# A change to a kernel

A Trainium2 kernel in Tile for eight cores. Each change is traced through the code before it is run; then its result is given, and at the end why.

## The inputs

From the reference program:

~~~python
kernel_name = 'mk_xattn_ffn_d1_seqx_r2_6a3d5d'
~~~

The reference program's inputs, by name, type and shape, before any split over the cores:

~~~text
x: bfloat16 [2, 2048, 512]
ctx_1024: bfloat16 [2, 128, 512]
L0_xattn_Wq: bfloat16 [512, 512]
L0_xattn_Wk: bfloat16 [512, 512]
L0_xattn_Wv: bfloat16 [512, 512]
L0_xattn_Wo: bfloat16 [512, 512]
L0_xattn_gq: bfloat16 [32]
L0_xattn_bq: bfloat16 [32]
L0_xattn_gk: bfloat16 [32]
L0_xattn_bk: bfloat16 [32]
L0_ffn_Win: bfloat16 [512, 64]
L0_ffn_bin_: bfloat16 [64]
L0_ffn_W1: bfloat16 [64, 16]
L0_ffn_b1: bfloat16 [64, 16]
L0_ffn_W2: bfloat16 [64, 16]
L0_ffn_b2: bfloat16 [64]
L0_ffn_Wout: bfloat16 [64, 512]
L0_ffn_bout: bfloat16 [512]
~~~

## The kernel

This version passes the check below.

~~~python
import concourse.bass as bass
import concourse.tile as tile
from concourse import mybir
from concourse.libnrt import PhysicalAddress
from concourse.replica_groups import get_dma_mask_from_physical, logical_to_physical_core_id
BF = mybir.dt.bfloat16
F32 = mybir.dt.float32
ACT = mybir.ActivationFunctionType
ALU = mybir.AluOpType
AX = mybir.AxisListType
ENG = mybir.EngineType
D = 512
H = 16
HD = 32
KV = 128
M = 64
NT = 4
EPS = 1e-5
SCALE = 1.0 / float(HD) ** 0.5
BOUND = 30.0
ORDER = (
    "cT n10 consts cTe na0 k rl0 rx0 ke n11 na1 rl1 n30 rx1 kc ksq n31 xT0 xTe0 kv n12 kln gp kex fl xT1 q0 "
    "gpp n13 kn g4 qh0 na2 na3 xTe1 gc q1 rl2 rx2 qe0 tm kb gb c0 vv qe1 tme sq0 cb ec c1 nm2 vve fpp n32 vb "
    "v0 xT2 sq1 kt fpe fpw v1 xTe2 kte ln0 ex0 n33 xT3 sd ln1 q2 qn0 s0b s0a flp cs ex1 xTe3 qe2 flx wt c2 cse "
    "qn1 e0a wte q3 ww vx sq2 v2 qe3 av0a e0b r0a ln2 wwe s1b s1a sa0 av0b sa1 e1a o0a sae0 sa2 ex2 c3 r0b wwb "
    "sae1 qn2 o0b sq3 av1a sae2 oT0 wi1 r1a o1a wi0 v3 oTe0 e1b sg0 s2b s2a ln3 sc0 av1b fpc r1b e2b wo0 o1b "
    "oT1 fpool bn0 av2b r2b e2a oTe1 ba0 ex3 rsl0 av2a o2b x2e0 wo1 r2a qn3 o2a sg1 rsx0 sb0 st0 oT2 bn1 ba1 "
    "ste0 oTe2 s3b rsl1 x2e1 s3a wi2 h0 sc1 wo2 hh0 rsx1 e3b sg2 e3a sb1 bn2 st1 ste1 g0 av3b sc2 ba2 gT0 av3a "
    "x2e2 h1 r3b fi0a rsl2 r3a f0a fi0b o3b y0a rsx2 sb2 f0b wi3 o3a hh1 y0b oT3 st2 ste2 h2 g1 oTe3 hh2 wo3 "
    "bn3 fi1a gT1 f1a fi1b f1b ba3 y1a y1b rsl3 sa3 sg3 sae3 sc3 g2 rsx3 sb3 fi2a st3 x2e3 gT2 f2a ste3 fi2b "
    "f2b fi3b y2a h3 hh3 fi3a g3 y2b gT3 f3b f3a y3a y3b"
).split()
GROUPS = {"near": (1, 2, 3), "far": (4, 5, 6, 7)}
PIECES = [n for n in ORDER if n[0] == "y"]
ON_ACT = frozenset((
    "cTe ke xTe0 xTe1 qe1 oTe1 sb0 ste0 oTe2 x2e1 gT0 x2e2 y0a sb2 y0b oTe3 gT1 y1a y1b gT2 ste3 y2a y2b gT3 "
    "y3a"
).split())
ON_POOL = frozenset((
    "n32 n33 qn1 qn2 qn3"
).split())
ON_F32 = frozenset((
    "xTe3"
).split())
HALVED = ""
POST = "oT oTe wi wo bn x2e ba rsl rsx sg sc sb st ste h hh g gT fi f y".split()
HEAT = {"": 9, "cT": 5, "k": 4}
def swapped(r):
    return (r & 1) | ((r & 2) << 1) | ((r & 4) >> 1)
def input_shard_spec():
    return {
        "x": ("core_b", ("core_a", "hbm"), None),
        "ctx_1024": ("core_b", None, None),
        "L0_xattn_Wk": (None, ("core_a", "hbm")),
        "L0_xattn_Wv": (None, ("core_a", "hbm")),
    }
def kernel(tc, ins, outs):
    nc = tc.nc
    out = outs[0]
    x = ins["x"]
    ctx = ins["ctx_1024"]
    xt_view = x[:, :, :].rearrange("b (p t) d -> p (b t) d", t=NT)
    out_view = out[:, :, :].rearrange("b (r p t) d -> p (b r) t d", t=NT, p=128)
    from contextlib import ExitStack
    with ExitStack() as es:
        const = es.enter_context(tc.tile_pool(name="const", bufs=1))
        work = es.enter_context(tc.tile_pool(name="work", bufs=NT))
        ps_s = es.enter_context(tc.tile_pool(name="ps_s", bufs=2, space=bass.MemoryType.PSUM))
        ps = es.enter_context(tc.tile_pool(name="ps", bufs=4, space=bass.MemoryType.PSUM))
        recvs = [const.tile([128, 8, NT, D], BF, name=f"recv{i}") for i in range(2)]
        ysends = [const.tile([128, NT, D], BF, name=f"ysend{i}") for i in range(2)]
        knall = const.tile([128, 8, 128], BF, name="knall")
        vall = const.tile([128, 8, 128], BF, name="vall")
        wwall = const.tile([128, 8, M], BF, name="wwall")
        cc = es.enter_context(tc.collective(replica_groups=[list(range(8))],
                                         shared_outs=[r[:] for r in recvs] + [knall[:], vall[:], wwall[:]],
                                         sems=2 * len(PIECES) + 4))
        nc.scalar.preload_act_table_set("natural_log_exp_and_others")
        x_sb = const.tile([128, NT, D], BF, name="x_sb")
        c_sb = const.tile([128, D], BF, name="c_sb")
        wk = const.tile([128, 4, 128], BF, name="wk")
        wq = const.tile([128, 4, D], BF, name="wq")
        wv = const.tile([128, 4, 128], BF, name="wv")
        wo = const.tile([128, 4, D], BF, name="wo")
        win = const.tile([128, 4, M], BF, name="win")
        wout = const.tile([M + 1, D], BF, name="wout")
        gv = const.tile([HD, 3], BF, name="gv")
        fp = const.tile([M, 50], BF, name="fp")
        def wview(n):
            return ins[n][:, :].rearrange("(k p) n -> p k n", p=128)
        nc.sync.dma_start(x_sb[:, 0], xt_view[:, 0])
        nc.sync.dma_start(c_sb[:], ctx[0, :, :])
        nc.sync.dma_start(wk[:], ins["L0_xattn_Wk"][:, :].rearrange("(p k) n -> p k n", k=4))
        nc.sync.dma_start(x_sb[:, 1], xt_view[:, 1])
        for h in range(2):
            nc.sync.dma_start(wq[:, :, h * 256:(h + 1) * 256], wview("L0_xattn_Wq")[:, :, h * 256:(h + 1) * 256])
        nc.sync.dma_start(x_sb[:, 2], xt_view[:, 2])
        nc.sync.dma_start(x_sb[:, 3], xt_view[:, 3])
        for i, n in enumerate(("gq", "gk", "bq")):
            nc.sync.dma_start(gv[:, i:i + 1], ins["L0_xattn_" + n][:].unsqueeze(1))
        nc.sync.dma_start(wv[:], ins["L0_xattn_Wv"][:, :].rearrange("(p k) n -> p k n", k=4))
        ident = const.tile([128, 128], BF, name="ident")
        blk = const.tile([128, 4, HD], BF, name="blk")
        dup = const.tile([M, 2, M], BF, name="dup")
        eye2 = const.tile([128, M], BF, name="eye2")
        mean = const.tile([128, 128], BF, name="mean")
        epst = const.tile([128, 1], F32, name="epst")
        gT4 = const.tile([M + 1, NT, 128], BF, name="gT4")
        zeros = const.tile([128, 128], BF, name="zeros")
        nc.vector.memset(zeros[:], 0.0)
        nc.vector.memset(epst[:], EPS)
        nc.vector.memset(blk[:], 1.0 / HD)
        nc.vector.memset(mean[:], 1.0 / D)
        nc.vector.memset(gT4[M:M + 1, :, :], 1.0)
        with tc.manual_schedule(engines={ENG.Pool}):
            nc.gpsimd.memset(ident[:], 1.0)
            nc.gpsimd.affine_select(out=ident[:], in_=ident[:], pattern=[[-1, 128]], compare_op=ALU.is_equal,
                                    fill=0.0, base=0, channel_multiplier=1)
            nc.gpsimd.affine_select(out=blk[:], in_=blk[:], pattern=[[-HD, 4], [0, HD]], compare_op=ALU.is_ge,
                                    fill=0.0, base=0, channel_multiplier=1)
            nc.gpsimd.affine_select(out=blk[:], in_=blk[:], pattern=[[HD, 4], [0, HD]], compare_op=ALU.is_ge,
                                    fill=0.0, base=HD - 1, channel_multiplier=-1)
            nc.gpsimd.dma_start(fp[:, 0:16], ins["L0_ffn_W1"][:, :])
            nc.gpsimd.dma_start(fp[:, 16:32], ins["L0_ffn_b1"][:, :])
            nc.gpsimd.dma_start(fp[:, 32:48], ins["L0_ffn_W2"][:, :])
            nc.gpsimd.dma_start(fp[:, 48:49], ins["L0_ffn_bin_"][:].unsqueeze(1))
            nc.gpsimd.dma_start(fp[:, 49:50], ins["L0_ffn_b2"][:].unsqueeze(1))
            nc.gpsimd.tensor_copy(dup[:], ident[0:M, 0:M].unsqueeze(1).to_broadcast([M, 2, M]))
            nc.gpsimd.tensor_tensor(eye2[:], ident[:, 0:M], ident[:, M:2 * M], ALU.add)
        blk2 = blk[:].rearrange("p a b -> p (a b)")
        cen = const.tile([128, 128], BF, name="cen")
        one = const.tile([HD, 1], BF, name="one")
        nc.vector.memset(one[:], 1.0)
        warm = ps_s.tile([128, 2, 4, 128], F32, name="warm", tag="s")
        def heat(n):
            for _ in range(n):
                nc.tensor.matmul(warm[:, 0, 0, :], zeros[:], zeros[:],
                                 start=True, stop=True)
        rep = const.tile([HD, 4, HD], BF, name="rep")
        gp = const.tile([HD, 2], BF, name="gp")
        gsq = const.tile([HD, 2], F32, name="gsq")
        gfl = const.tile([HD, 2], BF, name="gfl")
        flag = const.tile([1, 1], mybir.dt.int32, name="flag")
        g4 = const.tile([128, 2], F32, name="g4")
        gc = const.tile([128, 128], BF, name="gc")
        tmat = const.tile([128, 128], BF, name="tmat")
        gbsel = const.tile([128, 4], BF, name="gbsel")
        cT = const.tile([128, 4, 128], BF, name="cT")
        kT = const.tile([128, 128], BF, name="kT")
        kn = const.tile([128, 128], BF, name="kn")
        vloc = const.tile([128, 128], BF, name="vloc")
        kt = const.tile([128, 4, 128], BF, name="kt")
        ec = const.tile([128, H], F32, name="ec")
        vx = const.tile([128, H, HD + 1], BF, name="vx")
        pf = const.tile([128, 25], F32, name="pf")
        bb = const.tile([128, 8], F32, name="bb")
        w1e = const.tile([128, 8, 128], BF, name="w1e")
        nb1e = const.tile([128, 8, 128], BF, name="nb1e")
        w2sel = const.tile([128, 8, 128], BF, name="w2sel")
        nc.vector.memset(w2sel[:], 0.0)
        wb = const.tile([M, 16], F32, name="wb")
        gcon = const.tile([M, 1], F32, name="gcon")
        winc = const.tile([128, 4, M], BF, name="winc")
        mv1 = const.tile([128, NT, 2], F32, name="mv1")
        rs1 = const.tile([128, NT, 1], F32, name="rs1")
        nm1 = const.tile([128, NT, 1], F32, name="nm1")
        sd1 = const.tile([128, NT, 1], F32, name="sd1")
        wchT = const.tile([128, 4, 128], BF, name="wchT")
        wwl = const.tile([128, M], BF, name="wwl")
        out_set = [0]
        P = {}
        S = {}
        def psum(n, shape, dt=F32):
            P[n] = ps.tile(shape, dt, name="p_" + n, tag="m")
            return P[n]
        def sbuf(n, t, shape, dt=BF):
            S[n + t] = work.tile(shape, dt, name=n)
            return S[n + t]
        def evac(n, dst, src):
            if n in ON_ACT:
                nc.scalar.copy(dst, src)
            else:
                nc.vector.tensor_copy(dst, src)
        def transposes(n, en, src, ks):
            mm = en in ON_ACT or en in ON_F32
            p = psum(n, [128, len(ks), 128], F32 if mm else BF)
            for z, k in enumerate(ks):
                blk_k = src[:, k, :] if n == "cT" else src[:, k * 128:(k + 1) * 128]
                if mm:
                    nc.tensor.matmul(p[:, z, :], blk_k, ident[:], start=True, stop=True)
                else:
                    nc.tensor.transpose(p[:, z, :], blk_k, ident[:])
        def proj_T(n, w, rhsT, dts):
            if n not in P:
                psum(n, [128, 4, 128])
            for dt in dts:
                for k in range(4):
                    nc.tensor.matmul(P[n][:, dt, :], w[:, k, dt * 128:(dt + 1) * 128], rhsT[:, k, :],
                                     start=(k == 0), stop=(k == 3))
        def rsqrt_eps(dst, tmp, var):
            nc.scalar.activation(tmp, var, ACT.Ln, bias=epst[0:var.shape[0], 0:1])
            nc.scalar.activation(dst, tmp, ACT.Exp, scale=-0.5)
        def consts():
            nc.vector.tensor_tensor(cen[:], ident[:], blk2, ALU.subtract)
            nc.vector.tensor_copy(rep[:], ident[0:HD, 0:HD].unsqueeze(1).to_broadcast([HD, 4, HD]))
        def gp_():
            nc.vector.tensor_tensor(gp[:, 0:1], gv[:, 0:1], gv[:, 1:2], ALU.mult)
            nc.vector.tensor_tensor(gp[:, 1:2], gv[:, 2:3], gv[:, 1:2], ALU.mult)
        def fl():
            nc.gpsimd.tensor_tensor(gsq[:], gp[:], gp[:], ALU.mult)
            nc.gpsimd.tensor_scalar(gfl[:], gsq[:], BOUND * BOUND / HD, None, ALU.is_gt)
        def flp():
            p = psum("flp", [1, 1])
            for z in range(2):
                nc.tensor.matmul(p[:], one[:], gfl[:, z:z + 1], start=(z == 0), stop=(z == 1))
        def flx():
            nc.vector.tensor_copy(flag[:], P["flp"][:])
        def gpp():
            nc.tensor.matmul(psum("gpp", [128, 2])[:], rep[:].rearrange("p a b -> p (a b)"), gp[:],
                             start=True, stop=True)
        def g4_():
            nc.vector.tensor_copy(g4[:], P["gpp"][:])
        def gc_():
            nc.vector.tensor_scalar(gc[:], cen[:], g4[:, 0:1], None, ALU.mult)
        def gb_():
            nc.vector.tensor_scalar(gbsel[:], blk[:, :, 0], g4[:, 1:2], float(HD), ALU.mult, ALU.mult)
        def tm():
            nc.tensor.matmul(psum("tm", [128, 128])[:], cen[:], gc[:], start=True, stop=True)
        def tme():
            nc.vector.tensor_copy(tmat[:], P["tm"][:])
        def cT_():
            transposes("cT", "cTe", c_sb[:].rearrange("s (p k) -> s k p", k=4), range(4))
        def cTe():
            evac("cTe", cT[:], P["cT"][:])
        def k_():
            p = psum("k", [128, 128])
            for k in range(4):
                nc.tensor.matmul(p[:], wk[:, k, :], cT[:, k, :], start=(k == 0), stop=(k == 3))
        def ke():
            evac("ke", kT[:], P["k"][:])
        def kc():
            nc.tensor.matmul(psum("kc", [128, 128])[:], cen[:], kT[:], start=True, stop=True)
        def ksq():
            nc.scalar.activation(sbuf("sq", "k", [128, 128])[:], P["kc"][:], ACT.Square)
        def kv():
            nc.tensor.matmul(psum("kv", [128, 128])[:], blk2, S["sqk"][:], start=True, stop=True)
        def kln():
            nc.scalar.activation(sbuf("lnv", "k", [128, 128], F32)[:], P["kv"][:], ACT.Ln, bias=epst[:, 0:1])
        def kex():
            nc.scalar.activation(sbuf("rr", "k", [128, 128])[:], S["lnvk"][:], ACT.Exp, scale=-0.5)
        def kn_():
            nc.vector.tensor_tensor(kn[:], P["kc"][:], S["rrk"][:], ALU.mult)
        def share(dst, src, sem):
            inc = cc.remote_dma_broadcast_einops(dst[:], src[:], remote_sem=sem, repeat="R p f -> S p R f")
            cc.wait_inc(sem, inc, acquire=[dst[:]])
        def kb():
            share(knall, kn, cc.sems[2 * len(PIECES) + 1])
            nc.gpsimd.memset(wo[0:1, 0, 0:1], 0.0)
            nc.sync.dma_start(wo[:], wview("L0_xattn_Wo"))
            nc.sync.dma_start(win[:], wview("L0_ffn_Win"))
            nc.sync.dma_start(wout[0:M, :], ins["L0_ffn_Wout"][:, :])
            nc.sync.dma_start(wout[M:M + 1, :], ins["L0_ffn_bout"][:].unsqueeze(0))
        def vb():
            share(vall, vloc, cc.sems[2 * len(PIECES) + 2])
        def kt_():
            nc.tensor.matmul(psum("kt", [128, 2, 2, 128])[:], tmat[:],
                             knall[:].rearrange("p (a r) k -> p a r k", a=2)[:, :, bass.ds(b_pe * 2, 2), :],
                             start=True, stop=True)
        def kte():
            evac("kte", kt[:].rearrange("p (a r) k -> p a r k", a=2), P["kt"][:])
        def cb():
            p = psum("cb", [128, H])
            for dt in range(4):
                nc.tensor.matmul(p[:, dt * 4:dt * 4 + 4], knall[:, bass.ds(b_pe * 2 + dt // 2 * 4 + dt % 2, 1), :].squeeze(1), gbsel[:],
                                 start=True, stop=True)
        def ec_():
            nc.scalar.activation(ec[:], P["cb"][:], ACT.Exp, scale=SCALE)
        def vv():
            p = psum("vv", [128, 128])
            for k in range(4):
                nc.tensor.matmul(p[:], cT[:, k, :], wv[:, k, :], start=(k == 0), stop=(k == 3))
        def vve():
            evac("vve", vloc[:], P["vv"][:])
        def vbatch():
            v_ = vall[:].rearrange("p (a r) (h d) -> p a (r h) d", a=2, d=HD)[:, :, bass.ds(b_dve * 8, 8), :]
            return vx[:].rearrange("p (a j) d -> p a j d", a=2)[:, :, :, 0:HD], v_
        def vx_():
            dst, v_ = vbatch()
            nc.vector.tensor_tensor(dst, v_, ec[:].rearrange("p (a j) -> p a j", a=2).unsqueeze(3).to_broadcast([128, 2, 8, HD]),
                                    ALU.mult)
            nc.vector.tensor_copy(vx[:, :, HD:HD + 1], ec[:].unsqueeze(2))
        def fpp():
            nc.tensor.matmul(psum("fpp", [128, 50])[:], dup[:].rearrange("p a b -> p (a b)"), fp[:],
                             start=True, stop=True)
        def fpe():
            p = P["fpp"]
            nc.vector.tensor_copy(pf[:, 24:25], p[:, 48:49])
            for jj in range(2):
                sl = slice(jj * M, (jj + 1) * M)
                nc.vector.tensor_copy(pf[sl, 0:24].rearrange("p (i j) -> p i j", i=3),
                                      p[sl, 0:48].rearrange("p (i j) -> p i j", i=3)[:, :, jj * 8:jj * 8 + 8])
        def fpw():
            nc.vector.scalar_tensor_tensor(bb[:], pf[:, 0:8], pf[:, 24:25], pf[:, 8:16], ALU.mult, ALU.add)
        def fpc():
            nc.vector.scalar_tensor_tensor(wb[:], fp[:, 0:16], pf[0:M, 24:25], fp[:, 16:32], ALU.mult, ALU.add)
            nc.vector.tensor_tensor(wb[:], wb[:], fp[:, 32:48], ALU.mult)
            nc.vector.tensor_reduce(gcon[:], wb[:], AX.X, ALU.add)
            nc.vector.tensor_tensor(gcon[:], gcon[:], fp[:, 49:50], ALU.add)
        def fpool():
            nc.gpsimd.tensor_copy(w1e[:], pf[:, 0:8].unsqueeze(2).to_broadcast([128, 8, 128]))
            nc.gpsimd.tensor_scalar(nb1e[:], bb[:].unsqueeze(2).to_broadcast([128, 8, 128]), -1.0, 0.0,
                                    ALU.mult, ALU.add)
            nc.gpsimd.tensor_tensor(w2sel[:, :, 0:M], eye2[:].unsqueeze(1).to_broadcast([128, 8, M]),
                                    pf[:, 16:24].unsqueeze(2).to_broadcast([128, 8, M]), ALU.mult)
        def cs_():
            p = psum("cs", [128, M])
            for k in range(4):
                nc.tensor.matmul(p[:], mean[:], win[:, k, :], start=(k == 0), stop=(k == 3))
        def cse():
            nc.vector.tensor_tensor(winc[:], win[:], P["cs"][:].unsqueeze(1).to_broadcast([128, 4, M]), ALU.subtract)
        def wt():
            transposes("wt", "wte", wo[:, bass.ds(pid_pe % 4, 1), :].squeeze(1), range(4))
        def wte():
            evac("wte", wchT[:], P["wt"][:])
        def ww():
            p = psum("ww", [128, M])
            for k in range(4):
                nc.tensor.matmul(p[:], wchT[:, k, :], winc[:, k, :], start=(k == 0), stop=(k == 3))
        def wwe():
            evac("wwe", wwl[:], P["ww"][:])
        def wwb():
            share(wwall, wwl, cc.sems[2 * len(PIECES) + 3])
        def sd():
            nc.gpsimd.tensor_scalar(sd1[:], mv1[:, :, 1:2], EPS, 0.0, ALU.add, ALU.add)
            nc.gpsimd.tensor_tensor(sd1[:], sd1[:], rs1[:], ALU.mult)
        def n1(t, i):
            nc.vector.bn_stats(sbuf("l1st", t, [128, 6], F32)[:], x_sb[:, i, :])
        def na(t, i):
            nc.vector.bn_aggr(mv1[:, i, :], S["l1st" + t][:])
        def rl(t, i):
            j = slice(i, NT if i == 2 else i + 1)
            nc.scalar.activation(rs1[:, j, :], mv1[:, j, 1:2], ACT.Ln, bias=epst[:, 0:1])
        def rx(t, i):
            j = slice(i, NT if i == 2 else i + 1)
            nc.scalar.activation(rs1[:, j, :], rs1[:, j, :], ACT.Exp, scale=-0.5)
        def nm(t, i):
            nc.gpsimd.tensor_tensor(nm1[:, 2:NT, :], mv1[:, 2:NT, 0:1], rs1[:, 2:NT, :], ALU.mult)
            nc.gpsimd.tensor_scalar(nm1[:, 2:NT, :], nm1[:, 2:NT, :], -1.0, 0.0, ALU.mult, ALU.add)
        def n3(t, i):
            xh = sbuf("xh", t, [128, D])
            if "n3" + t in ON_POOL:
                nc.gpsimd.tensor_scalar(xh[:], x_sb[:, i, :], rs1[:, i, :], nm1[:, i, :], ALU.mult, ALU.add)
            else:
                nc.vector.tensor_scalar(xh[:], x_sb[:, i, :], mv1[:, i, 0:1], rs1[:, i, :], ALU.subtract, ALU.mult)
        def xT(t, i):
            transposes("xT" + t, "xTe" + t, S["xh" + t], range(4))
        def xTe(t, i):
            evac("xTe" + t, sbuf("xT", t, [128, 4, 128])[:], P["xT" + t][:])
        def q(t, i):
            proj_T("q" + t, wq, S["xT" + t], range(2 if t == "0" else 4))
        def qh(t, i):
            proj_T("q" + t, wq, S["xT" + t], range(2, 4))
        def qe(t, i):
            evac("qe" + t, sbuf("qT", t, [128, 4, 128])[:], P["q" + t][:])
        def c(t, i):
            nc.tensor.matmul(psum("c" + t, [128, 4, 128])[:], cen[:], S["qT" + t][:], start=True, stop=True)
        def sq(t, i):
            nc.scalar.activation(sbuf("sq", t, [128, 4, 128])[:], P["c" + t][:], ACT.Square)
        def v(t, i):
            nc.tensor.matmul(psum("v" + t, [128, 4, 128])[:], blk2, S["sq" + t][:], start=True, stop=True)
        def ln(t, i):
            nc.scalar.activation(sbuf("lnv", t, [128, 4, 128], F32)[:], P["v" + t][:], ACT.Ln, bias=epst[:, 0:1])
        def ex(t, i):
            nc.scalar.activation(sbuf("rr", t, [128, 4, 128])[:], S["lnv" + t][:], ACT.Exp, scale=-0.5)
        def qn(t, i):
            e_ = nc.gpsimd if "qn" + t in ON_POOL else nc.vector
            e_.tensor_tensor(sbuf("qn", t, [128, 4, 128])[:], S["qT" + t][:], S["rr" + t][:], ALU.mult)
        def s(t, i, h):
            if h == "b":
                return
            ps4 = [ps_s.tile([128, 2, 4, 128], F32, name="p_s", tag="s") for _ in "ab"]
            P["s" + t + "a"], P["s" + t + "b"] = ps4
            for dt in range(4):
                for r in range(4):
                    nc.tensor.matmul(ps4[r // 2][:, r % 2, dt, :], kt[r * HD:(r + 1) * HD, dt, :],
                                     S["qn" + t][r * HD:(r + 1) * HD, dt, :], start=True, stop=True)
        def e(t, i, h):
            nc.scalar.activation(sbuf("pr" + h, t, [128, 2, 4, 128])[:], P["s" + t + h][:], ACT.Exp, scale=SCALE)
        def av(t, i, h):
            p = psum("av" + t + h, [128, 2, 4, HD + 1])
            for rr in range(2):
                r = "ab".index(h) * 2 + rr
                for dt in range(4):
                    nc.tensor.matmul(p[:, rr, dt, :], S["pr" + h + t][:, rr, dt, :], vx[:, dt * 4 + r, :],
                                     start=True, stop=True)
        def r(t, i, h):
            nc.vector.reciprocal(sbuf("rd" + h, t, [128, 2, 4, 1], F32)[:], P["av" + t + h][:, :, :, HD:HD + 1])
        def o(t, i, h):
            if "o" + t not in S:
                sbuf("o", t, [128, H, HD])
            ov = S["o" + t][:].rearrange("p (a r) d -> p r a d", r=4)
            r0 = "ab".index(h) * 2
            nc.vector.tensor_tensor(ov[:, r0:r0 + 2], P["av" + t + h][:, :, :, 0:HD],
                                    S["rd" + h + t][:].to_broadcast([128, 2, 4, HD]), ALU.mult)
        def half(h, n):
            return range(n) if h is None else range("ab".index(h) * n // 2, ("ab".index(h) + 1) * n // 2)
        def halved(t):
            return t in HALVED and not out_set[0]
        def cols(h):
            return slice(half(h, D)[0], half(h, D)[-1] + 1)
        def oT(t, i, h=None):
            n = t + (h or "")
            transposes("oT" + n, "oTe" + n, S["o" + t][:].rearrange("p h d -> p (h d)"), half(h, 4))
        def oTe(t, i, h=None):
            n = t + (h or "")
            evac("oTe" + n, sbuf("oT", n, [128, len(half(h, 4)), 128])[:], P["oT" + n][:])
        def wi(t, i, h=None):
            p = psum("wo" + t + (h or ""), [128, len(half(h, D))])
            nc.tensor.matmul(p[:], ident[:], x_sb[:, i, cols(h)], start=True, stop=False)
        def wo_(t, i, h=None):
            for k in range(4):
                oTk = S["oT" + t][:, k, :] if h is None else S["oT" + t + "ab"[k // 2]][:, k % 2, :]
                nc.tensor.matmul(P["wo" + t + (h or "")][:], oTk, wo[:, k, cols(h)], start=False, stop=(k == 3))
        def x2e(t, i, h=None):
            if "x2" + t not in S:
                sbuf("x2", t, [128, D])
            evac("x2e" + t + (h or ""), S["x2" + t][:, cols(h)], P["wo" + t + (h or "")][:])
        def bn(t, i, h=None):
            if "l2st" + t not in S:
                sbuf("l2st", t, [128, 2, 6], F32)
            nc.vector.bn_stats(S["l2st" + t][:, 1 if h == "b" else 0, :], P["wo" + t + (h or "")][:])
        def ba(t, i):
            st_ = S["l2st" + t][:, 0:2 if halved(t) else 1, :]
            nc.vector.bn_aggr(sbuf("mv", t, [128, 2], F32)[:], st_)
        def rsl(t, i):
            nc.scalar.activation(sbuf("rs", t, [128, 1], F32)[:], S["mv" + t][:, 1:2], ACT.Ln, bias=epst[:, 0:1])
        def rsx(t, i):
            nc.scalar.activation(S["rs" + t][:], S["rs" + t][:], ACT.Exp, scale=-0.5)
        def sa(t, i):
            p = psum("sa" + t, [128, M])
            for k in range(4):
                nc.tensor.matmul(p[:], S["xT" + t][:, k, :], winc[:, k, :], start=(k == 0), stop=(k == 3))
        def sae(t, i):
            nc.vector.tensor_scalar(sbuf("sae", t, [128, M], F32)[:], P["sa" + t][:], sd1[:, i, :], None, ALU.mult)
        def sg(t, i):
            p = psum("sg" + t, [128, M])
            for k in range(4):
                nc.tensor.matmul(p[:], S["oT" + t][:, k, :], wwall[:, k, :], start=(k == 0), stop=(k == 3))
        def sc(t, i):
            nc.vector.tensor_tensor(sbuf("sc", t, [128, M])[:], P["sg" + t][:], S["sae" + t][:], ALU.add)
        def sb(t, i):
            d = sbuf("sd", t, [128, 2, M])
            src = S["sc" + t][:].unsqueeze(1).to_broadcast([128, 2, M])
            if "sb" + t in ON_ACT:
                nc.scalar.activation(d[:], src, ACT.Copy, scale=S["rs" + t][:, 0:1])
            else:
                nc.vector.tensor_scalar(d[:], src, S["rs" + t][:, 0:1], None, ALU.mult)
        def st(t, i):
            nc.tensor.matmul(psum("st" + t, [128, 128])[:], S["sd" + t][:].rearrange("p a m -> p (a m)"),
                             ident[:], start=True, stop=True)
        def ste(t, i):
            evac("ste" + t, sbuf("sT", t, [128, 128])[:], P["st" + t][:])
        def h_(t, i, h=None):
            n = len(half(h, 8))
            j = slice(half(h, 8)[0], half(h, 8)[-1] + 1)
            nc.vector.tensor_tensor(sbuf("h", t + (h or ""), [128, n, 128])[:],
                                    S["sT" + t][:].unsqueeze(1).to_broadcast([128, n, 128]), w1e[:, j, :], ALU.mult)
        def hh(t, i, h=None):
            n = t + (h or "")
            j = slice(half(h, 8)[0], half(h, 8)[-1] + 1)
            nc.vector.tensor_tensor(S["h" + n][:], S["h" + n][:], nb1e[:, j, :], ALU.max)
        def g(t, i, h=None):
            if "g" + t not in P:
                psum("g" + t, [128, 128])
            for z, j in enumerate(half(h, 8)):
                nc.tensor.matmul(P["g" + t][:], w2sel[:, j, :], S["h" + t + (h or "")][:, z, :],
                                 start=(j == 0), stop=(j == 7))
        def gT_(t, i):
            if "gT" + t in ON_ACT:
                nc.scalar.activation(gT4[0:M, i, :], P["g" + t][0:M, :], ACT.Identity, bias=gcon[:, 0:1])
            else:
                nc.vector.tensor_scalar(gT4[0:M, i, :], P["g" + t][0:M, :], gcon[:, 0:1], None, ALU.add)
        def fi(t, i, h=None):
            p = psum("f" + t + (h or ""), [128, len(half(h, D))])
            nc.tensor.matmul(p[:], ident[:], S["x2" + t][:, cols(h)], start=True, stop=False)
        def f(t, i, h=None):
            nc.tensor.matmul(P["f" + t + (h or "")][:], gT4[:, i, :], wout[:, cols(h)], start=False, stop=True)
        def y(t, i, h=None):
            evac("y" + t + (h or ""), ysends[out_set[0]][:, i, cols(h)], P["f" + t + (h or "")][:])
        steps = dict(consts=consts, gp=gp_, fl=fl, flp=flp, flx=flx, gpp=gpp, g4=g4_, gc=gc_, gb=gb_, tm=tm, tme=tme, cT=cT_, cTe=cTe, k=k_,
                     ke=ke, kc=kc, ksq=ksq, kv=kv, kln=kln, kex=kex, kn=kn_, kb=kb, vb=vb, vve=vve, kt=kt_, kte=kte, cb=cb, ec=ec_, vv=vv,
                     vx=vx_, fpp=fpp, fpe=fpe, fpw=fpw, fpc=fpc, fpool=fpool, cs=cs_, cse=cse, wt=wt, wte=wte, ww=ww, wwe=wwe, wwb=wwb, sd=sd)
        tile_steps = dict(n1=n1, na=na, rl=rl, rx=rx, nm=nm, n3=n3, xT=xT, xTe=xTe, q=q, qh=qh, qe=qe, c=c, sq=sq, v=v, ln=ln,
                          ex=ex, qn=qn, s=s, e=e, av=av, r=r, o=o, oT=oT, oTe=oTe, wi=wi, wo=wo_, x2e=x2e, bn=bn,
                          ba=ba, rsl=rsl, rsx=rsx, sa=sa, sae=sae, sc=sc, sg=sg, sb=sb, st=st, ste=ste, h=h_, hh=hh, g=g,
                          gT=gT_, fi=fi, f=f, y=y)
        with tc.manual_schedule(engines={ENG.PE, ENG.Activation, ENG.DVE, ENG.Pool}):
            pid_pe = nc.tensor.partition_id()
            b_pe = (pid_pe // 2) % 2
            b_dve = (nc.vector.partition_id() // 2) % 2
            heat(HEAT[""])
            for name in ORDER:
                if name in steps:
                    steps[name]()
                elif name[-1] in "ab":
                    tile_steps[name[:-2]](name[-2], int(name[-2]), name[-1])
                else:
                    tile_steps[name[:-1]](name[-1], int(name[-1]))
                heat(HEAT.get(name, 0))
        def exchange(z0, pieces):
            recv, ysend = recvs[z0], ysends[z0]
            for arm in tc.SwitchCoreId([ENG.Pool, ENG.SP], n=256):
                lr = arm.logical % 8
                blk_ = swapped(lr)
                base = (arm.logical - lr) % 128
                def phys(rank):
                    return logical_to_physical_core_id(base + rank, arm.pa.node_id)
                def mask(rank):
                    return get_dma_mask_from_physical(phys(rank), phys(0))
                if lr == 0 and z0 == 0:
                    cc.wait_entry_barrier(synchronizes=[])
                def incs(g):
                    return sum(bin(mask(swapped(o))).count("1") for o in GROUPS[g])
                def send(t, h, sem):
                    pa = PhysicalAddress.from_phys(phys(0), node_id=arm.pa.node_id)
                    cc.remote_dma(recv[:, blk_, t, cols(h)], ysend[:, t, cols(h)], remote_sem=cc.sems[sem],
                                  pid=pa.pnc, routing_id=pa.rid, dma_engine_mask=mask(lr))
                if z0:
                    sem = 2 * len(PIECES)
                    if lr != 0:
                        send(slice(0, NT), None, sem)
                        continue
                    cc.wait_inc(cc.sems[sem], sum(incs(g) for g in GROUPS), acquire=[recv[:, 1:8]])
                    nc.sync.dma_start(out_view[:, 0], ysend[:])
                    nc.sync.dma_start(out_view[:, 1:8].rearrange("p r t d -> p r (t d)"),
                                      recv[:, 1:8].rearrange("p r t d -> p r (t d)"))
                    continue
                j = 0
                for t, parts in pieces:
                    if lr == 0:
                        nc.sync.dma_start(out_view[:, 0, t], ysend[:, t])
                        for k, (h, g) in enumerate((h, g) for h in parts for g in GROUPS):
                            rows = slice(GROUPS[g][0], GROUPS[g][-1] + 1)
                            cc.wait_inc(cc.sems[j + k], incs(g), acquire=[recv[:, rows, t, cols(h)]])
                            nc.sync.dma_start(out_view[:, rows, t, cols(h)], recv[:, rows, t, cols(h)])
                    else:
                        for k, h in enumerate(parts):
                            send(t, h, j + 2 * k + (blk_ in GROUPS["far"]))
                    j += 2 * len(parts)
        parts_of = {}
        for n in PIECES:
            parts_of.setdefault(int(n[1]), []).append(n[2:] or None)
        exchange(0, list(parts_of.items()))
        unsafe = nc.values_load(flag[0:1, 0:1], min_val=0, max_val=2 * HD)
        with tc.If(unsafe > 0):
            out_set[0] = 1
            gbB = const.tile([128, 128], BF, name="gbB")
            nc.vector.tensor_copy(gbB[:], g4[:, 1:2].to_broadcast([128, 128]))
            kng = const.tile([128, 4, 128], BF, name="kng")
            nc.vector.tensor_copy(kng[:].rearrange("p (a r) k -> p a r k", a=2),
                                  knall[:].rearrange("p (a r) k -> p a r k", a=2)[:, :, bass.ds(b_dve * 2, 2), :])
            nc.vector.tensor_copy(*vbatch())
            for i in range(NT):
                t = str(i)
                sbuf("o", t, [128, H, HD])
                ov = S["o" + t][:].rearrange("p (a r) d -> p r a d", r=4)
                for r_ in range(4):
                    sm = psum("sm", [128, 4, 128])
                    rows = slice(r_ * HD, (r_ + 1) * HD)
                    for dt in range(4):
                        nc.tensor.matmul(sm[:, dt, :], S["qn" + t][rows, dt, :], kt[rows, dt, :], start=True, stop=False)
                        nc.tensor.matmul(sm[:, dt, :], gbB[rows, :], kng[rows, dt, :], start=False, stop=True)
                    mx = work.tile([128, 4, 1], F32, name="mx")
                    nc.vector.tensor_reduce(mx[:, :, 0], sm[:], AX.X, ALU.max)
                    sd_ = work.tile([128, 4, 128], F32, name="sd_")
                    nc.vector.tensor_tensor(sd_[:], sm[:], mx[:].to_broadcast([128, 4, 128]), ALU.subtract)
                    pm = work.tile([128, 4, 128], BF, name="pm")
                    nc.scalar.activation(pm[:], sd_[:], ACT.Exp, scale=SCALE)
                    den = work.tile([128, 4, 1], F32, name="den")
                    nc.vector.tensor_reduce(den[:, :, 0], pm[:], AX.X, ALU.add)
                    nc.vector.reciprocal(den[:], den[:])
                    pt = psum("pt", [128, 4, 128], BF)
                    for dt in range(4):
                        nc.tensor.transpose(pt[:, dt, :], pm[:, dt, :], ident[:])
                    pT = work.tile([128, 4, 128], BF, name="pT")
                    nc.vector.tensor_copy(pT[:], pt[:])
                    av_ = psum("avm", [128, 4, HD])
                    for dt in range(4):
                        nc.tensor.matmul(av_[:, dt, :], pT[:, dt, :], vx[:, dt * 4 + r_, 0:HD], start=True, stop=True)
                    nc.vector.tensor_tensor(ov[:, r_], av_[:], den[:].to_broadcast([128, 4, HD]), ALU.mult)
                for key in ("x2", "l2st"):
                    S.pop(key + t)
                P.pop("g" + t)
                for name in POST:
                    tile_steps[name](t, i)
            exchange(1, [])
~~~

## The check

Each version is built for the chip and then run in the instruction-level simulator with its race detector on. The run must end, and the outputs must be finite and agree with the reference within bounds. A version can fail by a data race, a semaphore race, a deadlock, NaN or inf, wrong values, a read of memory that it has not written, or a refusal by the build. The simulator fills memory that was never written with NaN and refuses most reads of bytes that still belong to an earlier tile. Tile gives a tile its slot at its first write; tiles of one tag take their slots in the order in which the code first writes them, while other ready work may be reordered; a deadlock over slots is found when the kernel is built.

## Change 1, to the kernel above

~~~diff
--- before.py
+++ after.py
@@ -19,28 +19,28 @@
 SCALE = 1.0 / float(HD) ** 0.5
 BOUND = 30.0
 ORDER = (
-    "cT n10 consts cTe na0 k rl0 rx0 ke n11 na1 rl1 n30 rx1 kc ksq n31 xT0 xTe0 kv n12 kln gp kex fl xT1 q0 "
-    "gpp n13 kn g4 qh0 na2 na3 xTe1 gc q1 rl2 rx2 qe0 tm kb gb c0 vv qe1 tme sq0 cb ec c1 nm2 vve fpp n32 vb "
-    "v0 xT2 sq1 kt fpe fpw v1 xTe2 kte ln0 ex0 n33 xT3 sd ln1 q2 qn0 s0b s0a flp cs ex1 xTe3 qe2 flx wt c2 cse "
-    "qn1 e0a wte q3 ww vx sq2 v2 qe3 av0a e0b r0a ln2 wwe s1b s1a sa0 av0b sa1 e1a o0a sae0 sa2 ex2 c3 r0b wwb "
-    "sae1 qn2 o0b sq3 av1a sae2 oT0 wi1 r1a o1a wi0 v3 oTe0 e1b sg0 s2b s2a ln3 sc0 av1b fpc r1b e2b wo0 o1b "
-    "oT1 fpool bn0 av2b r2b e2a oTe1 ba0 ex3 rsl0 av2a o2b x2e0 wo1 r2a qn3 o2a sg1 rsx0 sb0 st0 oT2 bn1 ba1 "
-    "ste0 oTe2 s3b rsl1 x2e1 s3a wi2 h0 sc1 wo2 hh0 rsx1 e3b sg2 e3a sb1 bn2 st1 ste1 g0 av3b sc2 ba2 gT0 av3a "
-    "x2e2 h1 r3b fi0a rsl2 r3a f0a fi0b o3b y0a rsx2 sb2 f0b wi3 o3a hh1 y0b oT3 st2 ste2 h2 g1 oTe3 hh2 wo3 "
-    "bn3 fi1a gT1 f1a fi1b f1b ba3 y1a y1b rsl3 sa3 sg3 sae3 sc3 g2 rsx3 sb3 fi2a st3 x2e3 gT2 f2a ste3 fi2b "
-    "f2b fi3b y2a h3 hh3 fi3a g3 y2b gT3 f3b f3a y3a y3b"
+    "n10 cT consts na0 cTe k n11 na1 rl0 rx0 n30 rl1 xT0 rx1 ke n31 xTe0 n12 n13 kc xT1 ksq na2 q0 na3 kv qh0 "
+    "xTe1 gp fpp kln kex fpe rl2 q1 kn gpp cs qe0 fpw c0 rx2 g4 qe1 cse kb gc vv sq0 gb nm2 vve n32 c1 n33 tm "
+    "v0 xT2 tme sq1 ln0 kt ex0 xT3 xTe2 v1 kte vb q2 qn0 xTe3 ln1 qe2 cb s0b ex1 s0a fl sa0 ec sd q3 c2 sae0 "
+    "e0b e0a sq2 vx av0b qe3 wt qn1 fpool r0b s1b wte s1a sa1 av0a ww e1a o0b c3 sq3 sae1 r0a wwe v2 o0a av1a "
+    "oT0 wi0 r1a e1b o1a v3 oTe0 ln2 ex2 fpc av1b r1b wo0 o1b qn2 ln3 oT1 s2b oTe1 wwb bn0 ex3 s2a sg0 wi1 e2b "
+    "e2a wo1 sc0 qn3 ba0 rsl0 x2e0 s3b bn1 av2b rsx0 r2b x2e1 ba1 av2a sb0 s3a sg1 r2a rsl1 sa2 o2b o2a st0 "
+    "sc1 oT2 rsx1 sae2 ste0 sb1 h0 oTe2 sa3 sae3 wi2 st1 sg2 ste1 hh0 sc2 wo2 g0 h1 e3b fi0a av3b e3a bn2 gT0 "
+    "hh1 f0a x2e2 y0a ba2 rsl2 rsx2 av3a r3b r3a fi0b f0b y0b g1 o3b o3a oT3 sb2 st2 gT1 fi1a f1a ste2 h2 wi3 "
+    "fi1b oTe3 wo3 hh2 bn3 f1b flp y1a y1b g2 sg3 flx fi2a ba3 gT2 sc3 rsl3 rsx3 f2a fi2b y2a sb3 f2b y2b st3 "
+    "ste3 x2e3 fi3a h3 hh3 fi3b g3 gT3 f3a y3a f3b y3b"
 ).split()
 GROUPS = {"near": (1, 2, 3), "far": (4, 5, 6, 7)}
 PIECES = [n for n in ORDER if n[0] == "y"]
 ON_ACT = frozenset((
-    "cTe ke xTe0 xTe1 qe1 oTe1 sb0 ste0 oTe2 x2e1 gT0 x2e2 y0a sb2 y0b oTe3 gT1 y1a y1b gT2 ste3 y2a y2b gT3 "
+    "cTe ke xTe1 qe0 qe1 vve x2e1 sb0 ste0 sb1 oTe2 ste1 gT0 x2e2 y0a y0b gT1 oTe3 y1a y1b y2a ste3 x2e3 gT3 "
     "y3a"
 ).split())
 ON_POOL = frozenset((
-    "n32 n33 qn1 qn2 qn3"
+    "n33 qn1 qn3"
 ).split())
 ON_F32 = frozenset((
-    "xTe3"
+    "xTe2 xTe3 oTe1"
 ).split())
 HALVED = ""
 POST = "oT oTe wi wo bn x2e ba rsl rsx sg sc sb st ste h hh g gT fi f y".split()
@@ -90,15 +90,15 @@
             return ins[n][:, :].rearrange("(k p) n -> p k n", p=128)
         nc.sync.dma_start(x_sb[:, 0], xt_view[:, 0])
         nc.sync.dma_start(c_sb[:], ctx[0, :, :])
-        nc.sync.dma_start(wk[:], ins["L0_xattn_Wk"][:, :].rearrange("(p k) n -> p k n", k=4))
         nc.sync.dma_start(x_sb[:, 1], xt_view[:, 1])
         for h in range(2):
             nc.sync.dma_start(wq[:, :, h * 256:(h + 1) * 256], wview("L0_xattn_Wq")[:, :, h * 256:(h + 1) * 256])
+        nc.sync.dma_start(wk[:], ins["L0_xattn_Wk"][:, :].rearrange("(p k) n -> p k n", k=4))
         nc.sync.dma_start(x_sb[:, 2], xt_view[:, 2])
+        nc.sync.dma_start(wv[:], ins["L0_xattn_Wv"][:, :].rearrange("(p k) n -> p k n", k=4))
         nc.sync.dma_start(x_sb[:, 3], xt_view[:, 3])
         for i, n in enumerate(("gq", "gk", "bq")):
             nc.sync.dma_start(gv[:, i:i + 1], ins["L0_xattn_" + n][:].unsqueeze(1))
-        nc.sync.dma_start(wv[:], ins["L0_xattn_Wv"][:, :].rearrange("(p k) n -> p k n", k=4))
         ident = const.tile([128, 128], BF, name="ident")
         blk = const.tile([128, 4, HD], BF, name="blk")
         dup = const.tile([M, 2, M], BF, name="dup")
~~~

### Trace

1. Hunks in order.
   - `ORDER` is replaced: the issue order of all steps on PE, ACT, DVE and Pool. It affects PSUM tags "m" (4 slots) and "s" (2 slots) and every SBUF tile the steps use.
   - `ON_ACT` changes: for example `qe0`, `vve`, `sb1`, `ste1` and `x2e3` go to ACT, while `xTe0`, `oTe1`, `sb2`, `gT2` and `y2b` leave it.
   - `ON_POOL` shrinks to `n33 qn1 qn3`.
   - `ON_F32` becomes `xTe2 xTe3 oTe1`.
   - The input DMAs of `wk` and `wv` move within the `nc.sync` sequence.

2. DMA moves. `wk` is still loaded before the ordered section, and so is `wv`. Their readers are `k_` and `vv`. All input loads are traced ahead of the steps, so Tile records the write before the read. Only arrival times change, and the destinations are the same bytes, so this hunk closes.

3. `ON_F32`. `transposes` takes `mm = en in ON_ACT or en in ON_F32`, and for `oTe1` and `xTe2` it allocates F32 `[128, 4, 128]`, which is 4·128·4 = 2048 bytes, exactly one bank. The matmul against `ident` uses BF operands with F32 output, and the DVE copy then casts to BF. `xTe0` leaves ACT and is not in `ON_F32`, so its PSUM tile is BF and `nc.tensor.transpose` writes BF, unit step, 128 elements per block. The Trainium skill's PSUM page lets a transpose write its input dtype, with each element at its own address for even, aligned runs. Legal.

4. `ON_ACT` and `ON_POOL`. `vve` on ACT reads PSUM `P["vv"]`, and ACT may read PSUM. `qn1`, `qn3` and `n33` on Pool read only SBUF (`qT`, `rr`, `x_sb`, `rs1`, `nm1`). `n33` needs `nm2`, which comes before it ("gb nm2 vve n32 c1 n33"). `n32` now runs on DVE with `mv1` and `rs1`. `rl2` covers slices 2 and 3 and follows `na2` and `na3`, and `rx2` precedes `nm2`. These close.

5. First trips of the order, by hand. `cT` (PSUM tile 1), `cTe`, `k` (2), `xT0` (3), `ke`, `xTe0`, `kc` (4), `xT1` (5, with tile 1 freed by `cTe`), `ksq`, `q0` (6, tile 2 freed by `ke`), `kv` (7, tile 3 freed by `xTe0`), `qh0`, `xTe1`, `fpp` (8). At `fpp` the live tiles are `kc`, `q0` and `kv`, and `xT1` is released by `xTe1`.
   Could `fpp` instead wait on `kc`, whose last reader `kn` sits behind `fpe` on DVE? Only under strict rotation of slots. The pool is described as allocating from free slots, and `xT1`'s slot comes free without needing `kn`, so no cycle is shown.

6. Next trips. `q1` is allocated after `kln` and `fpe` have released `kv` and `fpp`. `gpp` follows `kn`. At `cs` the live tiles are `q0`, `q1`, `gpp` and `cs`, four in all. `c0` takes the slot `qe0` frees, and `qe0` precedes it. `vv` follows `g4`, `qe1` and `cse`. No slot cycle shows here.

7. Now each step's SBUF sources. What does `cs` read? Its line is `nc.tensor.matmul(p[:], mean[:], win[:, k, :], start=(k == 0), stop=(k == 3))` for k = 0..3. `mean` is memset on DVE before the section. `win` is `const.tile([128, 4, M], BF, name="win")`. The only writer in the printed code is `nc.sync.dma_start(win[:], wview("L0_ffn_Win"))`, and that line is inside `kb()`.

8. Position of `kb`. In the old order `kb` stands in the second line, "tm kb gb c0", and `cs` in the fourth, "s0a flp cs". In the new order the second line reads "kn gpp cs qe0 fpw c0 rx2 g4 qe1 cse kb". So `steps["cs"]()` is called, then `cse`, and only then `kb`. `cse` also reads it: `nc.vector.tensor_tensor(winc[:], win[:], P["cs"]...)`.

9. Could Tile order the DMA ahead anyway? Dependencies come from access history in trace order. At the moment `cs` is traced, `win` has no earlier writer, so the read gets no read-after-write edge. The later DMA instead becomes a write after those reads and must wait for them. `kb` is a Python function called once, at its own place in `ORDER`, so nothing traces its loads earlier. A `const` tile with one buffer has no previous contents under its name either.

10. Consequence. The matmul with k = 0 reads `win[:, 0, :]`, 64 BF elements in each of 128 partitions, none written, and the tile has not had its first write. The simulator has NaN there, or the access is rejected as a read of memory not written. If it went on, `winc` would be NaN, and through `ww`, `wwall`, `sg` and `sa` it would reach `sc`. The event met first is the unwritten read itself.

11. Remaining `kb` loads. `wo` is read by `wt` (line 4 of the order) and `wo0`, both after `kb`; `wout` by `f0a`, after. `knall` is read by `kt` and `cb`, after. `vall` is read by `vx`, after `vb`. `wwall` is read by `sg0`, after `wwb`. `ec` precedes `vx`, `sd` precedes `sae0`, and `fpool` precedes `h0`. `flp` and `flx` move late, but `values_load(flag...)` comes after the whole section. These all close.

12. "s" slots: `s1b` allocates its pair after `e0b` and `e0a`, and `s2b` after `e1a` and `e1b`. These close.

13. Weighing. The slot question at `fpp` stays open only under an allocation rule that is not described. The read of `win` by `cs` ahead of its only load holds on every schedule, since it is fixed by the order of tracing. The forecast is a read of memory never written, met at `cs`, with NaN as the alternative appearance of the same fault.

Verdict before the run: it reads memory that it has not written, or goes out of bounds (chance of passing: 3 in 100).

### Result

The version read memory that it had not written, or went out of bounds.

~~~text
concourse.bass_interp.WorkerFailure: Worker process crashed during simulation: 1 (exit code 1), 2 (exit code 1), 3 (exit code 1), 4 (exit code 1), 5 (exit code 1), 6 (exit code 1), 7 (exit code 1), 8 (exit code 1)
Worker 1 raised RuntimeError: Attempt to read data for sbuf tensor win_123 (id: 19) accessed memory that's uninitialized
(The other workers' errors are in this exception's `raised`, and on stderr.)
~~~

## Trying a fix

Steps 7 to 10 found the fault. The message's `win_123` is the tile `win`, read by `cs`, while its only load stands in `kb()`, later in the new `ORDER`. The load must precede `cs`. Moving it to the input loads keeps the new order whole.

~~~diff
--- before.py
+++ after.py
@@ -100,4 +100,5 @@
         for i, n in enumerate(("gq", "gk", "bq")):
             nc.sync.dma_start(gv[:, i:i + 1], ins["L0_xattn_" + n][:].unsqueeze(1))
+        nc.sync.dma_start(win[:], wview("L0_ffn_Win"))
         ident = const.tile([128, 128], BF, name="ident")
         blk = const.tile([128, 4, HD], BF, name="blk")
@@ -258,5 +259,4 @@
             nc.gpsimd.memset(wo[0:1, 0, 0:1], 0.0)
             nc.sync.dma_start(wo[:], wview("L0_xattn_Wo"))
-            nc.sync.dma_start(win[:], wview("L0_ffn_Win"))
             nc.sync.dma_start(wout[0:M, :], ins["L0_ffn_Wout"][:, :])
             nc.sync.dma_start(wout[M:M + 1, :], ins["L0_ffn_bout"][:].unsqueeze(0))
~~~

The load of `win` is now traced before the ordered section, so `cs` and `cse` wait for it. No tile or byte of space is added. Followed in program order, tag "m" never holds more than four live tiles, for example `q0`, `q1`, `gpp`, `cs` and later `f1a`, `wo3`, `f1b`, `flp`. The other loads in `kb()` precede their readers. What remains is a fault that the first failure hid. Chance of passing: 88 in 100.

The patched version passed the check.

The run confirms that hoisting the load of `win` lets the change pass; the patched version was not run on a chip. It tests no hunk of the change alone. The patch cures the fault: `cs` and `cse` now follow the load. The new `ORDER` stays whole, and only the load's place in `kb()`, after the share of `kn`, is given up. Moving `cs` and `cse` behind `kb` in `ORDER` is another place to mend.

## Why change 1 failed

The deciding rule comes from Tile's access history: a read traced before the only write gets no dependency on it, and the later DMA must instead wait for that read. The starting kernel has "tm kb gb c0" ahead of "flp cs", which protected these lines.

A chip would be harmed too (not run): `cs` and `winc` would be formed from whatever SBUF held. By the code, those values reach `sa`, `ww`, `wwall` and so the output; nothing in the code checks them.

The trace in hindsight. Steps 7 and 8 decided it. One detail of step 8 is false: it puts "s0a flp cs" in the fourth line of the old `ORDER`; that text is in the third line, which begins "v0 xT2 sq1 kt". `kb` still comes first there, so the finding stands. Step 2 is too wide where it says that all input loads are traced ahead of the steps: in the failing version those of `wo`, `win` and `wout` are traced inside `kb`. Step 12 names the wrong step: `s` returns at once for "b", so `s1a` and `s2a` allocate the pairs; both still come after the `e` steps named there, so its conclusion stands.

Step 10 left two appearances open, NaN or a rejected read; the message settles it as the rejected read. Step 5's doubt about a slot cycle at `fpp`, kept open in step 13, is settled as well: a slot deadlock is found at build, the failing version reached simulation, and the patched version, with the same `ORDER`, passed.

To carry over. When a change reorders a list of named steps, look inside each step for loads that do not match its name (here `kb` also loads `win`, `wo` and `wout`), and check that every reader of those tiles still comes later in the list.
